# A change to a kernel

A Trainium2 kernel in raw Bass. Each change is traced through the code before it is run; then its result is given, and at the end why.

## The inputs

From the reference program:

~~~python
kernel_name = 'mk_prb_d1_jaxref_r4_0bb327'
_drawn_inputs = setup_inputs
def setup_inputs(seed: int=0):
    np.random.seed(seed)
    _w = jnp.asarray
    def _L0_attn_setup():
        import jax, jax.numpy as jnp
        import numpy as np
        H = 16
        SEG = 512
        DIL = 8
        BLOCK_M = 64
        key = jax.random.key(seed)
        k1, k2, k3 = jax.random.split(key, 3)
        B, M, D = (2, 2048, 256)
        x = jax.random.normal(k1, (B, M, D), dtype=jnp.float32)
        Wqkv = jax.random.normal(k2, (3 * D, D), dtype=jnp.float32) * 0.02
        Wout = jax.random.normal(k3, (D, D), dtype=jnp.float32) * 0.02
        return {'x': x, 'Wqkv': Wqkv, 'Wout': Wout}
    _L0_attn_in = _L0_attn_setup()
    def _L0_ffn_setup():
        import jax, jax.numpy as jnp
        import numpy as np
        HIDDEN = 256
        INTER = 1024
        key = jax.random.key(seed)
        k1, k2, k3, k4, k5 = jax.random.split(key, 5)
        hidden_states = jax.random.normal(k1, (4, 512, HIDDEN), dtype=jnp.float32)
        W1 = jax.random.normal(k2, (HIDDEN, INTER), dtype=jnp.float32) * (1.0 / np.sqrt(HIDDEN))
        b1 = jax.random.normal(k3, (INTER,), dtype=jnp.float32) * 0.02
        W2 = jax.random.normal(k4, (INTER, HIDDEN), dtype=jnp.float32) * (1.0 / np.sqrt(INTER))
        b2 = jax.random.normal(k5, (HIDDEN,), dtype=jnp.float32) * 0.02
        return {'hidden_states': hidden_states, 'W1': W1, 'b1': b1, 'W2': W2, 'b2': b2}
    _L0_ffn_in = _L0_ffn_setup()
    _d = {'L0_attn_x': _L0_attn_in['x'], 'L0_attn_Wqkv': _L0_attn_in['Wqkv'], 'L0_attn_Wout': _L0_attn_in['Wout'], 'L0_ffn_W1': _L0_ffn_in['W1'], 'L0_ffn_b1': _L0_ffn_in['b1'], 'L0_ffn_W2': _L0_ffn_in['W2'], 'L0_ffn_b2': _L0_ffn_in['b2']}
    _x0 = _d['L0_attn_x']
    _d['L0_attn_x'] = jax.random.normal(jax.random.fold_in(jax.random.key(seed), 1), (16, 1024, 256), dtype=_x0.dtype)
    del _x0
    return _d
def setup_inputs(seed=0):
    import zlib
    import numpy as np
    out = dict(_drawn_inputs(seed))
    spreads = {}
    factors = {'L0_attn_Wqkv': 5.357, 'L0_attn_Wout': 5.332, 'L0_ffn_b1': 4.93, 'L0_ffn_b2': 3.541}
    for name, (base, spread) in spreads.items():
        noise = np.random.default_rng([zlib.crc32(name.encode()), seed]).standard_normal(out[name].shape)
        drawn = base * np.exp(spread * noise) if base else spread * noise
        out[name] = jnp.asarray(drawn.astype(out[name].dtype))
    for name, factor in factors.items():
        out[name] = (out[name] * factor).astype(out[name].dtype)
    return out
~~~

## The kernel

This version passes the check below. Parts that the changes do not touch are left out, as marked.

~~~python
from contextlib import ExitStack
import concourse.bass as bass
from concourse import mybir
F32 = mybir.dt.float32
F32R = mybir.dt.float32r
ALU = mybir.AluOpType
ACT = mybir.ActivationFunctionType
AX = mybir.AxisListType
P = 128
H = 16
HD = 16
SEG = 512
DIL = 8
BLOCK_M = 64
KEYS = SEG // DIL
T = SEG // P
NB = SEG // BLOCK_M
PB = P // NB
PAIRS = H // 2
PW = 2 * HD
PR = 3 * PW
QUADS = 2
D = H * HD
DH = D // P
EPS = 1e-5
GUARD = 1e-10
def ln_attention_ffn(nc, x, wq_t, wkv_t, wout_t, w1, b1, w2, b2, out):
    NSEG = x.shape[0] * x.shape[1] // SEG
    INTER = w1.shape[1]
    NH = INTER // P
    SCALE = float(HD) ** -0.5
    HBUF = 4
    LAG = 2
    EARLY = 5
    RP = 4
    YB = 2
    PAIR_ORDER = [half * (PAIRS // 2) + j for j in range(PAIRS // 2) for half in range(DH)]
    PACKED = 16 * 6
    assert D == 256 and x.shape[2] == D and NSEG % 2 == 0 and NH == PAIRS and 2 * KEYS == P
    assert T == 4 and PB * NB == P
    x_rows = x.rearrange("b (s p t) d -> (b s) p t d", p=P, t=T)
    x_key_rows = x.rearrange("b (k i) d -> (b k) i d", i=DIL)[:, 0]
    out_rows = out.rearrange("b (s p t) d -> (b s) p t d", p=P, t=T)
    with ExitStack() as ctx:
        def sb(name, shape, dt):
            return ctx.enter_context(nc.sbuf_tensor(name, shape, dt))
        def sem(name):
            return ctx.enter_context(nc.semaphore(name))
        identity = sb("identity", [P, P], F32)
        k_mask_t = sb("k_mask_t", [P, P], F32)
        k_mask = sb("k_mask", [P, P], F32)
        head_ones = sb("head_ones", [P, PW], F32)
# ... lines 53 to 57 left out
        wkv = [sb(f"wkv_{n}", [P, DH, 2 * D], F32R) for n in ("hi", "lo")]
# ... lines 59 to 68 left out
        xn = sb("xn", [P, T, D], F32)
        xn_keys = sb("xn_keys", [P, D], F32)
        xt = [sb(f"xt_{n}", [P, 2, DH, SEG], F32R) for n in ("hi", "lo")]
        xkey = [sb(f"xkey_{n}", [P, DH, P], F32R) for n in ("hi", "lo")]
        q_part = [sb(f"q_{n}", [P, DH, SEG], F32R) for n in ("hi", "lo")]
        q_pack = sb("q_pack", [P, PAIRS, SEG], F32R)
        kv = sb("kv", [P, 2 * D], F32)
        v = sb("v", [P, 2, D], F32)
        k_full = sb("k_full", [P, 2, DH, P], F32)
        k_part = [sb(f"k_{n}", [P, DH, P], F32R) for n in ("hi", "lo")]
        k_pack = sb("k_pack", [P, PAIRS, P], F32R)
        s_max = sb("s_max", [P, PAIRS, NB], F32)
        w_exp = sb("w_exp", [P, PAIRS, SEG], F32)
        num = sb("num", [P, QUADS, SEG], F32)
        den = sb("den", [P, QUADS, SEG], F32)
# ... lines 84 to 92 left out
        wout_raw = y[:].rearrange("p a b c -> p (a b c)")[:, 3 * DH * D:].rearrange("p (c n) -> p c n", c=DH)
        def bank(name):
            return ctx.enter_context(nc.psum_tensor(name, [P, SEG], F32))
        misc = [bank(f"misc{i}") for i in range(2)]
        h_bank = [bank(f"h_bank{i}") for i in range(2)]
        s_bank = [bank(f"s_bank{i}") for i in range(2)]
        y_bank = [bank(f"y_bank{i}") for i in range(YB)]
        def key_banks(s):
            return (s_bank[0], s_bank[1]) if isinstance(s, int) and s == -2 else (misc[1], misc[0])
        const_loaded = sem("const_loaded")
        wqkv_loaded = sem("wqkv_loaded")
        w1_loaded = sem("w1_loaded")
# ... lines 105 to 108 left out
        masks_made = sem("masks_made")
        k_mask_psum = sem("k_mask_psum")
# ... lines 111 to 122 left out
        xkey_hi = sem("xkey_hi")
        xkey_lo = sem("xkey_lo")
        kv_psum = sem("kv_psum")
        kv_ready = sem("kv_ready")
        kt_psum = sem("kt_psum")
        k_ready = sem("k_ready")
        xt_psum = sem("xt_psum")
        xt_hi = sem("xt_hi")
        xt_lo = sem("xt_lo")
        q_psum = sem("q_psum")
        q_hi = sem("q_hi")
        q_lo = sem("q_lo")
        pair_packed = [sem(f"pair_packed{j}") for j in range(PAIRS // 2)]
        v_ready = sem("v_ready")
        k_hi = sem("k_hi")
        k_lo = sem("k_lo")
        s_psum = sem("s_psum")
        max_ready = sem("max_ready")
        s_shifted = sem("s_shifted")
        w_ready = sem("w_ready")
        pv_psum = sem("pv_psum")
        num_ready = sem("num_ready")
        den_ready = sem("den_ready")
# ... lines 146 to 157 left out
        def past(count):
            return max(count, 0) if isinstance(count, int) else count
        def iterations(eng, first_step, step):
            def fixed(s):
                step(s, s % 2, s >= 0, 0 <= s + 1 < NSEG, s + 2 < NSEG, s + 3 < NSEG)
# ... lines 163 to 170 left out
        def tiles(par):
            return T + 1 - par
        def tile_steps(s, ffn):
            if isinstance(s, int) and s == -1:
                return {i: i for i in range(LAG, EARLY)}, {i: i - LAG for i in range(LAG, EARLY)}
            if isinstance(s, int) and s == 0:
                return {LAG + 2 + i: EARLY + LAG + i for i in range(NH - EARLY - LAG)}, \
                       {LAG + 2 + i: EARLY - LAG + i for i in range(NH - EARLY)}
            if not ffn:
                return {}, {}
            return {i: i for i in range(LAG, NH)}, {i: i - LAG for i in range(LAG, NH)}
        def tail_tiles(s, attention):
            if isinstance(s, int) and s < 0:
                return 0, [(0, 1), (EARLY, EARLY + 1)][s + 2]
            return s + 1, (0, 1) if attention else ()
        splits = [(wkv_raw, wkv, wqkv_loaded, 32), (wq_raw, wq, wqkv_loaded, 32), (w1_raw, w1s, w1_loaded, 16),
                  (w2_raw, w2s, w2_loaded, 32), (wout_raw, wout, w2_loaded, 32)]
        def f32(tile):
            return tile.bitcast(F32)
        block = ctx.enter_context(nc.Block())
        @block.sync
        def _(sp):
            def load_x(seg, par):
                sp.dma_start(x_raw[:, par], x_rows[seg]).then_inc(x_loaded[par], 16)
            def load_keys(seg):
                sp.dma_start(x_keys[:], x_key_rows[bass.ds(seg * KEYS, P)]).then_inc(x_keys_loaded, 16)
            def first_step():
                load_keys(0)
                load_x(0, 0)
                sp.dma_start(wq_raw, wq_t.rearrange("(c p) n -> p c n", p=P)).then_inc(wqkv_loaded, 16)
                sp.dma_start(wkv_raw, wkv_t.rearrange("(c p) n -> p c n", p=P)).then_inc(wqkv_loaded, 16)
                sp.dma_start(w1_raw, w1.rearrange("(c p) n -> p c n", p=P)).then_inc(w1_loaded, 16)
                sp.dma_start(w2_raw, w2.rearrange("(c p) n -> p c n", p=P)).then_inc(w2_loaded, 16)
                sp.dma_start(wout_raw, wout_t.rearrange("(c p) n -> p c n", p=P)).then_inc(w2_loaded, 16)
                sp.dma_start(b1_cols[:], b1).then_inc(const_loaded, 16)
                sp.dma_start(b2_rows[:], b2.partition_broadcast(P)).then_inc(const_loaded, 16)
                load_x(1, 1)
                pack(-2)
            def pack(s):
                for j in range(PAIRS // 2):
                    if j == 0:
                        sp.wait_ge(k_hi, s + 3)
                        sp.wait_ge(k_lo, s + 3)
                    for r, part in enumerate((0, 0, 1)):
                        sp.dma_start(f32(k_pack[PW * r:PW * (r + 1), j::PAIRS // 2, :]),
                                     f32(k_part[part][PW * j:PW * (j + 1)])).then_inc(pair_packed[j], 16)
                    if j == 0:
                        sp.wait_ge(q_hi, (s + 3) * DH)
                        sp.wait_ge(q_lo, (s + 3) * DH)
                    for r, part in enumerate((0, 1, 0)):
                        sp.dma_start(f32(q_pack[PW * r:PW * (r + 1), j::PAIRS // 2, :]),
                                     f32(q_part[part][PW * j:PW * (j + 1)])).then_inc(pair_packed[j], 16)
            def step(s, par, ffn, attention, norm, load):
                if load:
                    sp.wait_ge(x_b2_ready, s + 2)
                    sp.wait_ge(xn_ready, s + 2)
                    load_x(s + 3, 1 - par)
                if load and par == 1:
                    sp.wait_ge(xn_keys_ready, s + 3)
                    load_keys(s + 3)
                if norm:
                    pack(s)
                if ffn:
                    sp.wait_ge(y_ready, (s + 1) * YB)
                    sp.dma_start(out_rows[s], y[:, par]).then_inc(y_stored[par], 16)
            iterations(sp, first_step, step)
            for par in range(2):
                sp.wait_ge(y_stored[par], 16 * (NSEG // 2))
        @block.gpsimd
        def _(pool):
            pool.memset(minus_half[:], -0.5).then_inc(consts_made, 1)
            pool.memset(eps[:], EPS).then_inc(consts_made, 1)
            pool.memset(identity[:], 0.0).then_inc(identity_zero, 1)
            pool.wait_ge(identity_zero, 1)
            pool.affine_select(out=identity[:], in_=identity[:], compare_op=ALU.not_equal, fill=1.0,
# ... lines 246 to 279 left out
            def step(s, par, ffn, attention, norm, load):
                first, _ = tile_steps(s, ffn)
                for i in range(LAG, NH):
                    if i in first:
                        hidden_lo(past(s), first[i])
                    if i == 2 and attention:
                        residual(s, par)
                    if i in (4, 6) and ffn:
                        attention_out(s, i // 2 - 2)
                    if i in (5, 7) and ffn:
                        attention_lo(s, i // 2 - 2, par)
                segment, tail = tail_tiles(s, attention)
                for i in tail:
                    hidden_lo(segment, i)
                if load:
                    inverse_deviation(s + 3, 1 - par)
            def first_step():
                inverse_deviation(0, 0)
                for i in range(LAG):
                    hidden_lo(0, i)
                inverse_deviation(1, 1)
            iterations(pool, first_step, step)
        @block.scalar
        def _(act):
            def split_hi(n):
                raw, parts, loaded, count = splits[n]
                act.wait_ge(loaded, count)
                act.copy(parts[0][:], raw).then_inc(w_hi, 1)
            def hidden(s, i):
                n = s * NH + i
                if isinstance(n, int) and n == 0:
                    act.wait_ge(const_loaded, 32)
                act.wait_ge(h_psum, n + 1)
                act.wait_ge(h_lo, past(n - HBUF + 1))
                act.wait_ge(h_used, past(n - HBUF + 1))
                act.activation(h_part[0][:, i % HBUF], h_bank[i % 2][:], ACT.Relu,
                               bias=b1_cols[:, i:i + 1]).then_inc(h_hi, 1)
                act.activation(h_full[:, i % HBUF], h_bank[i % 2][:], ACT.Relu,
                               bias=b1_cols[:, i:i + 1]).then_inc(h_ready, 1)
            def exponential(s, n):
                pair = PAIR_ORDER[n]
                act.wait_ge(s_shifted, (s + 1) * PAIRS + n + 1)
                act.activation(w_exp[:, pair], w_exp[:, pair], ACT.Exp).then_inc(w_ready, 1)
            def attention_hi(s, quad, par):
                act.wait_ge(att_ready, s * QUADS + quad + 1)
                act.wait_ge(y_psum, past((s - 1) * YB))
                act.copy(att_part[0][:, par, quad], att[:, quad]).then_inc(att_hi, 1)
            def attention_drain(s, quad):
                n = (s + 1) * QUADS + quad + 1
                act.wait_ge(pv_psum, n)
                act.wait_ge(att_ready, past(n - QUADS))
                act.copy(num[:, quad], misc[0][:]).then_inc(num_ready, 1)
                act.add(den[:, quad], misc[1][:], GUARD).then_inc(den_ready, 1)
            def keys_hi(s):
                act.wait_ge(xkey_psum, s + 4)
                act.wait_ge(kv_psum, past(s + 2))
                act.copy(xkey[0][:].rearrange("p c k -> p (c k)"),
                         key_banks(s)[0][:, 0:DH * P]).then_inc(xkey_hi, 2)
            def transposed_hi(s, par):
                act.wait_ge(h_psum, past((s + 1) * NH))
                for c in range(DH):
                    act.wait_ge(xt_psum, (s + 2) * DH + c + 1)
                    act.copy(xt[0][:, par, c], misc[c][:]).then_inc(xt_hi, 1)
            def queries_hi(s, m):
                act.wait_ge(q_psum, (s + 2) * DH + m + 1)
                act.copy(q_part[0][:, m], h_bank[m][:]).then_inc(q_hi, 1)
            def pair_keys_hi(s, par):
                act.wait_ge(k_ready, s + 3)
                act.copy(k_part[0][:], k_full[:, par]).then_inc(k_hi, 1)
            def first_step():
                for n in range(2):
                    split_hi(n)
                keys_hi(-2)
                transposed_hi(-2, 0)
                split_hi(2)
                queries_hi(-2, 0)
                pair_keys_hi(-2, 0)
                queries_hi(-2, 1)
                for n in range(3, len(splits)):
                    split_hi(n)
                for i in range(LAG):
                    hidden(0, i)
            def step(s, par, ffn, attention, norm, load):
                first, _ = tile_steps(s, ffn)
                for i in range(LAG, NH - 1):
                    if i == 3 and norm and par == 0:
                        keys_hi(s)
                    if attention:
                        exponential(s, i - LAG)
                    if i in first:
                        hidden(past(s), first[i])
                    if i == 5 and ffn:
                        attention_hi(s, 0, par)
                if norm:
                    transposed_hi(s, par)
                if NH - 1 in first:
                    hidden(s, NH - 1)
                if attention:
                    exponential(s, PAIRS - 3)
                if ffn:
                    attention_hi(s, 1, par)
                if attention:
                    exponential(s, PAIRS - 2)
                if norm:
                    pair_keys_hi(s, par)
                if attention:
                    exponential(s, PAIRS - 1)
                if norm:
                    for m in range(DH):
                        queries_hi(s, m)
                if attention:
                    attention_drain(s, 0)
                segment, tail = tail_tiles(s, attention)
                for i in tail:
                    hidden(segment, i)
                if attention:
                    attention_drain(s, 1)
            iterations(act, first_step, step)
        @block.vector
        def _(dve):
            def split_lo(n):
                raw, parts, loaded, count = splits[n]
                dve.wait_ge(loaded, count)
                dve.wait_ge(w_hi, n + 1)
                dve.tensor_tensor(parts[1][:], raw, f32(parts[0][:]), ALU.subtract).then_inc(w_lo, 1)
            dve.memset(k_mask_t[:], 0.0).then_inc(masks_zero, 1)
            dve.memset(head_ones[:], 0.0).then_inc(masks_zero, 1)
            dve.memset(v[:].rearrange("p s d -> p (s d)"), 0.0).then_inc(masks_zero, 1)
            dve.wait_ge(masks_zero, 3)
            for b in range(2):
                rows = slice(b * KEYS, (b + 1) * KEYS)
                dve.memset(k_mask_t[rows].rearrange("p (a b d) -> p a b d", b=2, d=HD)[:, :, b, :],
                           SCALE).then_inc(masks_made, 1)
                dve.memset(head_ones[rows, b * HD:(b + 1) * HD], 1.0).then_inc(masks_made, 1)
            dve.wait_ge(k_mask_psum, 1)
            dve.tensor_copy(k_mask[:], s_bank[1][:, 0:P]).then_inc(masks_made, 1)
            def statistics(s, par):
                dve.wait_ge(x_loaded[par], (s - par) * 8 + 16)
                for t in range(T):
                    op = dve.bn_stats(stats[:, t], x_raw[:, par, t])
                if par == 0:
                    dve.wait_ge(x_keys_loaded, s * 8 + 16)
                    op = dve.bn_stats(stats[:, T], x_keys[:])
                op.then_inc(stats_part, 1)
# ... lines 424 to 427 left out
            def statistics_done(s):
                dve.wait_ge(stats_part, s + 1)
                dve.wait_ge(var_ready, past(s))
            def normalise_keys(s):
                dve.wait_ge(stats_ready, s + 1)
                dve.wait_ge(rstd_ready, s + 1)
                dve.wait_ge(xkey_psum, past(s))
                dve.tensor_scalar(xn_keys[:], x_keys[:], mean_var[:, T, 0:1], rstd[:, T:T + 1],
                                  ALU.subtract, ALU.mult).then_inc(xn_keys_ready, 2)
            def keys_lo(s):
                dve.wait_ge(xkey_hi, s + 4)
                dve.tensor_tensor(xkey[1][:].rearrange("p c k -> p (c k)"), key_banks(s)[0][:, 0:DH * P],
                                  f32(xkey[0][:]).rearrange("p c k -> p (c k)"),
                                  ALU.subtract).then_inc(xkey_lo, 2)
            def drain_kv(s):
                dve.wait_ge(kv_psum, s + 4)
                dve.tensor_copy(kv[:], key_banks(s)[1][:]).then_inc(kv_ready, 2)
            def mask_k(s):
                dve.wait_ge(kt_psum, s + 4)
                kt = key_banks(s)[0][:, 0:DH * P].rearrange("p (c s k) -> p c s k", c=DH, s=2)
                for seg in range(2):
                    dve.tensor_tensor(k_full[:, seg].rearrange("p c (a k) -> p c a k", a=2),
                                      kt[:, :, seg].unsqueeze(2).to_broadcast([P, DH, 2, KEYS]),
                                      k_mask[:].rearrange("p (a k) -> p a k", a=2).unsqueeze(1).to_broadcast(
                                          [P, DH, 2, KEYS]), ALU.mult).then_inc(k_ready, 1)
            def normalise(s, par):
                dve.wait_ge(stats_ready, s + 1)
                dve.wait_ge(rstd_ready, s + 1)
                dve.wait_ge(xt_psum, past(s * DH))
                for t in range(T):
                    op = dve.tensor_scalar(xn[:, t], x_raw[:, par, t], mean_var[:, t, 0:1], rstd[:, t:t + 1],
                                           ALU.subtract, ALU.mult)
                op.then_inc(xn_ready, 1)
            def shift_scores(s, n):
                pair = PAIR_ORDER[n]
                ps = s_bank[n % 2][:].rearrange("p (t n i) -> p t n i", t=T, n=NB)
                dve.wait_ge(s_psum, (s + 1) * PAIRS + n + 1)
                dve.tensor_reduce(s_max[:, pair], ps.rearrange("p t n i -> p n t i"), AX.XY,
                                  ALU.max).then_inc(max_ready, 1)
                if n == 0:
                    dve.wait_ge(pv_psum, past((s + 1) * QUADS))
                dve.wait_ge(max_ready, (s + 1) * PAIRS + n + 1)
                top = s_max[:, pair].unsqueeze(1).unsqueeze(3).to_broadcast([P, T, NB, PB])
                dve.tensor_tensor(w_exp[:, pair].rearrange("p (t n i) -> p t n i", t=T, n=NB), ps, top,
                                  ALU.subtract).then_inc(s_shifted, 1)
            def invert_den(s, part):
                quad, n = part // (RP // QUADS), part % (RP // QUADS)
                columns = slice(n * SEG * QUADS // RP, (n + 1) * SEG * QUADS // RP)
                dve.wait_ge(den_ready, s * QUADS + quad + 1)
                dve.reciprocal(den[:, quad, columns], den[:, quad, columns]).then_inc(rden_ready, 1)
            def transposed_lo(s, par):
                for c in range(DH):
                    dve.wait_ge(xt_hi, (s + 2) * DH + c + 1)
                    dve.tensor_tensor(xt[1][:, par, c], misc[c][:], f32(xt[0][:, par, c]),
                                      ALU.subtract).then_inc(xt_lo, 1)
            def finish_projections(s, par):
                dve.wait_ge(k_hi, s + 3)
                dve.tensor_tensor(k_part[1][:], k_full[:, par], f32(k_part[0][:]), ALU.subtract).then_inc(k_lo, 1)
                for m in range(DH):
                    dve.wait_ge(q_hi, (s + 2) * DH + m + 1)
                    dve.tensor_tensor(q_part[1][:, m], h_bank[m][:], f32(q_part[0][:, m]),
                                      ALU.subtract).then_inc(q_lo, 1)
                dve.wait_ge(kv_ready, s + 3)
                dve.wait_ge(pv_psum, past((s + 1) * QUADS))
                for a in range(2):
                    dve.tensor_copy(
                        v[a * KEYS:(a + 1) * KEYS, par].rearrange("p (n a d) -> p n a d", a=2, d=HD)[:, :, a, :],
                        kv[par * KEYS:(par + 1) * KEYS, D:].rearrange("p (n a d) -> p n a d", a=2, d=HD)[:, :, a, :]
                    ).then_inc(v_ready, 1)
            def step(s, par, ffn, attention, norm, load):
                keys = norm and par == 0
                for n in range(PAIRS):
                    if n == 0 and keys:
                        normalise_keys(s + 2)
                    if n == 4 and keys:
                        drain_kv(s)
                    if n == 5 and keys:
                        mask_k(s)
                    if n == 6 and norm:
                        transposed_lo(s, par)
                    if attention:
                        shift_scores(s, n)
                    if n == 1 and norm:
                        normalise(s + 2, par)
                    if n == 1 and keys:
                        keys_lo(s)
                    if n in (2, 4) and ffn:
                        invert_den(s, RP // QUADS + n // 2 - 1)
                if norm:
                    finish_projections(s, par)
                if load:
                    statistics(s + 3, 1 - par)
                    statistics_done(s + 3)
                if attention:
                    invert_den(s + 1, 0)
                if load:
                    mean_variance(s + 3, 1 - par)
                if attention:
                    invert_den(s + 1, 1)
                if ffn:
                    dve.wait_ge(x_b2_ready, s + 1)
                    dve.wait_ge(y_stored[par], past((s - par) * 8))
                    for b in range(YB):
                        dve.wait_ge(y_psum, s * YB + b + 1)
                        dve.tensor_tensor(y[:, par, 2 * b:2 * b + 2],
                                          y_bank[b][:].rearrange("p (t d) -> p t d", t=2),
                                          x_b2[:, par, 2 * b:2 * b + 2], ALU.add).then_inc(y_ready, 1)
# ... lines 535 to 555 left out
        def _(pe):
            def three_products(ps, pairs, start, stop, alone=True):
                for c, (stationary, moving) in enumerate(pairs):
                    for n, (a, b) in enumerate(((0, 0), (0, 1), (1, 0))):
                        mm = pe.matmul(ps, stationary[a], moving[b], start=start and c == 0 and n == 0,
                                       stop=stop and c == len(pairs) - 1 and n == 2, skip_group_check=not alone)
                return mm
# ... lines 563 to 577 left out
            def second_product(s, i):
                n = s * NH + i
                if isinstance(s, int) and s == 0 and i == 0:
                    pe.wait_ge(w_lo, len(splits))
                pe.wait_ge(h_hi, n + 1)
                pe.wait_ge(h_lo, n + 1)
                for t in range(T):
                    if i == 0 and t % 2 == 0:
                        pe.wait_ge(y_ready, past((s - 1) * YB + t // 2 + 1))
                    mm = three_products(y_bank[t // 2][:, (t % 2) * D:(t % 2 + 1) * D],
                                        [([h[:, i % HBUF, t * P:(t + 1) * P] for h in h_part],
                                          [w[:, i, :] for w in w2s])], i == 0 and t % 2 == 0, False, alone=False)
                mm.then_inc(h_used, 1)
            def output_product(s, par):
                pe.wait_ge(att_hi, (s + 1) * QUADS)
                pe.wait_ge(att_lo, (s + 1) * QUADS)
                for t in range(T):
                    mm = three_products(y_bank[t // 2][:, (t % 2) * D:(t % 2 + 1) * D],
                                        [([a[:, par, m, t * P:(t + 1) * P] for a in att_part],
                                          [w[:, m, :] for w in wout]) for m in range(DH)],
                                        False, t % 2 == 1, alone=False)
                    if t % 2 == 1:
                        mm.then_inc(y_psum, 1)
            def scores(s, n):
                pair = PAIR_ORDER[n]
                if n % 2 == 0:
                    pe.wait_ge(pair_packed[n // 2], (s + 2) * PACKED)
                pe.wait_ge(s_shifted, past((s + 1) * PAIRS + n - 1))
                pe.matmul(s_bank[n % 2][:], k_pack[0:PR, pair], q_pack[0:PR, pair], start=True,
                          stop=True).then_inc(s_psum, 1)
            def transpose_x(s, par):
                pe.wait_ge(xn_ready, s + 3)
                pe.wait_ge(num_ready, past((s + 1) * QUADS))
                pe.wait_ge(den_ready, past((s + 1) * QUADS))
                if par == 0 and not (isinstance(s, int) and s == -2):
                    pe.wait_ge(kv_ready, s + 4)
                    pe.wait_ge(k_ready, s + 4)
                for c in range(DH):
                    for t in range(T):
                        mm = pe.transpose(misc[c][:, t * P:(t + 1) * P], xn[:, t, c * P:(c + 1) * P], identity[:])
                    mm.then_inc(xt_psum, 1)
            def transpose_keys(s):
                pe.wait_ge(xn_keys_ready, s + 4)
                pe.wait_ge(den_ready, past((s + 1) * QUADS))
                for c in range(DH):
                    mm = pe.transpose(key_banks(s)[0][:, c * P:(c + 1) * P], xn_keys[:, c * P:(c + 1) * P], identity[:])
                mm.then_inc(xkey_psum, 2)
            def keys_values(s):
                if isinstance(s, int) and s == -2:
                    pe.wait_ge(w_lo, 1)
                pe.wait_ge(xkey_hi, s + 4)
                pe.wait_ge(xkey_lo, s + 4)
                pe.wait_ge(num_ready, past((s + 1) * QUADS))
                three_products(key_banks(s)[1][:], [([k[:, c] for k in xkey], [w[:, c] for w in wkv]) for c in range(DH)],
                               True, True).then_inc(kv_psum, 2)
            def transpose_k(s):
                pe.wait_ge(kv_ready, s + 4)
                for m in range(DH):
                    mm = pe.transpose(key_banks(s)[0][:, m * P:(m + 1) * P], kv[:, m * P:(m + 1) * P], identity[:])
                mm.then_inc(kt_psum, 2)
            def queries(s, par, m):
                if isinstance(s, int) and s == -2:
                    pe.wait_ge(w_lo, 2)
                pe.wait_ge(xt_hi, (s + 3) * DH)
                pe.wait_ge(xt_lo, (s + 3) * DH)
                if isinstance(s, int) and s == -1:
                    pe.wait_ge(h_ready, EARLY)
                else:
                    pe.wait_ge(h_ready, past(s * NH + NH - 1 + m))
                three_products(h_bank[m][:], [([w[:, c, m * P:(m + 1) * P] for w in wq],
                                               [x_[:, par, c] for x_ in xt]) for c in range(DH)],
                               True, True).then_inc(q_psum, 1)
            def weighted_values(s, quad, par, norm):
                pe.wait_ge(v_ready, (s + 2) * 2)
                pe.wait_ge(w_ready, (s + 1) * PAIRS + PAIRS - (QUADS - 1 - quad))
                if quad == 0 and norm:
                    pe.wait_ge(xt_lo, (s + 3) * DH)
                else:
                    pe.wait_ge(num_ready, (s + 1) * QUADS + quad)
                    pe.wait_ge(den_ready, (s + 1) * QUADS + quad)
                pairs = range(quad * PAIRS // QUADS, (quad + 1) * PAIRS // QUADS)
                for j, pair in enumerate(pairs):
                    pe.matmul(misc[0][PW * j:PW * (j + 1), :], v[:, 1 - par, PW * pair:PW * (pair + 1)],
                              w_exp[:, pair], start=True, stop=True)
                for j, pair in enumerate(pairs):
                    mm = pe.matmul(misc[1][PW * j:PW * (j + 1), :], head_ones[:], w_exp[:, pair],
                                   start=True, stop=True)
                mm.then_inc(pv_psum, 1)
            def step(s, par, ffn, attention, norm, load):
                first, second = tile_steps(s, ffn)
                if attention:
                    scores(s, 0)
                    scores(s, 1)
                for i in range(LAG, NH):
                    if i == 3 and norm and par == 0:
                        transpose_keys(s)
                    if i == 5 and norm and par == 0:
                        keys_values(s)
                    if i == 6 and norm and par == 0:
                        transpose_k(s)
                    if i == NH - 1 and norm:
                        transpose_x(s, par)
                    if i in first:
                        first_product(past(s), first[i], par if ffn else 1 - par)
                    if attention and i > LAG:
                        scores(s, i - 1)
                    if i in second:
                        second_product(past(s), second[i])
                if ffn:
                    second_product(s, NH - 2)
                if attention:
                    scores(s, NH - 1)
                if norm:
                    for m in range(DH):
                        queries(s, par, m)
                if ffn:
                    second_product(s, NH - 1)
                if attention:
                    weighted_values(s, 0, par, norm)
                segment, tail = tail_tiles(s, attention)
                for i in tail:
                    first_product(segment, i, 1 - par if attention else par, norm)
                if attention:
                    weighted_values(s, 1, par, norm)
                if ffn:
                    output_product(s, par)
            pe.wait_ge(consts_made, 3)
            pe.wait_ge(masks_made, 4)
            pe.transpose(s_bank[1][:, 0:P], k_mask_t[:], identity[:]).then_inc(k_mask_psum, 1)
            def first_step():
                transpose_keys(-2)
                transpose_x(-2, 0)
                keys_values(-2)
                queries(-2, 0, 0)
                transpose_k(-2)
                queries(-2, 0, 1)
                for i in range(LAG):
                    first_product(0, i, 0)
            iterations(pe, first_step, step)
def kernel(L0_attn_x, L0_attn_Wqkv, L0_attn_Wout, L0_ffn_W1, L0_ffn_b1, L0_ffn_W2, L0_ffn_b2):
# ... lines 718 to 733 left out
    args = [nc.dram_tensor(name, a.shape, mybir.dt.from_np(a.dtype), kind="ExternalInput").ap()
            for name, a in arrays.items()]
    out = nc.dram_tensor("out", arrays["x"].shape, F32, kind="ExternalOutput").ap()
# ... lines 737 to 740 left out
~~~

## The check

Each version is built for the chip and then run in the instruction-level simulator with its race detector on. The run must end, and the outputs must be finite and agree with the reference within bounds. A version can fail by a data race, a semaphore race, a deadlock, NaN or inf, wrong values, a read of memory that it has not written, or a refusal by the build. The simulator fills memory that was never written with NaN and refuses most reads of bytes that still belong to an earlier tile. The race detector takes semaphore waits and drains, with what follows from them, as order. Queue order serves between TensorE's matmuls and transposes, except in the row-tile case below; on another engine it does not order a compute instruction's write after an earlier compute instruction's read, whatever the distance. It also counts as data races, when nothing orders them, two engines on one PSUM bank and 32-partition quadrant, reads included; two matmuls from different row tiles of one tiling mode into one bank and quadrant; and two Pool instructions in which different Q7 cores both read or both write the same 16 partitions, the cores being counted from each operand's start partition. A wait on an engine's compute instruction covers its earlier compute instructions. Most reads of SBUF or PSUM bytes last written under another tensor's name are refused, padding included.

## Change 1, to the kernel above

~~~diff
--- before.py
+++ after.py
@@ -34,8 +34,7 @@
     EARLY = 5
     RP = 4
     YB = 2
-    PAIR_ORDER = [half * (PAIRS // 2) + j for j in range(PAIRS // 2) for half in range(DH)]
-    PACKED = 16 * 6
+    GROUP = PAIRS // DH
     assert D == 256 and x.shape[2] == D and NSEG % 2 == 0 and NH == PAIRS and 2 * KEYS == P
     assert T == 4 and PB * NB == P
     x_rows = x.rearrange("b (s p t) d -> (b s) p t d", p=P, t=T)
@@ -71,12 +70,10 @@
         xt = [sb(f"xt_{n}", [P, 2, DH, SEG], F32R) for n in ("hi", "lo")]
         xkey = [sb(f"xkey_{n}", [P, DH, P], F32R) for n in ("hi", "lo")]
         q_part = [sb(f"q_{n}", [P, DH, SEG], F32R) for n in ("hi", "lo")]
-        q_pack = sb("q_pack", [P, PAIRS, SEG], F32R)
         kv = sb("kv", [P, 2 * D], F32)
         v = sb("v", [P, 2, D], F32)
         k_full = sb("k_full", [P, 2, DH, P], F32)
         k_part = [sb(f"k_{n}", [P, DH, P], F32R) for n in ("hi", "lo")]
-        k_pack = sb("k_pack", [P, PAIRS, P], F32R)
         s_max = sb("s_max", [P, PAIRS, NB], F32)
         w_exp = sb("w_exp", [P, PAIRS, SEG], F32)
         num = sb("num", [P, QUADS, SEG], F32)
@@ -93,12 +90,12 @@
         wout_raw = y[:].rearrange("p a b c -> p (a b c)")[:, 3 * DH * D:].rearrange("p (c n) -> p c n", c=DH)
         def bank(name):
             return ctx.enter_context(nc.psum_tensor(name, [P, SEG], F32))
-        misc = [bank(f"misc{i}") for i in range(2)]
         h_bank = [bank(f"h_bank{i}") for i in range(2)]
-        s_bank = [bank(f"s_bank{i}") for i in range(2)]
+        s_bank = [bank(f"s_bank{i}") for i in range(GROUP)]
+        xt_bank = s_bank[0:2]
+        pv_bank = [s_bank[2:4], s_bank[0:2]]
+        key_bank = (s_bank[3], s_bank[2])
         y_bank = [bank(f"y_bank{i}") for i in range(YB)]
-        def key_banks(s):
-            return (s_bank[0], s_bank[1]) if isinstance(s, int) and s == -2 else (misc[1], misc[0])
         const_loaded = sem("const_loaded")
         wqkv_loaded = sem("wqkv_loaded")
         w1_loaded = sem("w1_loaded")
@@ -132,7 +129,6 @@
         q_psum = sem("q_psum")
         q_hi = sem("q_hi")
         q_lo = sem("q_lo")
-        pair_packed = [sem(f"pair_packed{j}") for j in range(PAIRS // 2)]
         v_ready = sem("v_ready")
         k_hi = sem("k_hi")
         k_lo = sem("k_lo")
@@ -205,21 +201,6 @@
                 sp.dma_start(b1_cols[:], b1).then_inc(const_loaded, 16)
                 sp.dma_start(b2_rows[:], b2.partition_broadcast(P)).then_inc(const_loaded, 16)
                 load_x(1, 1)
-                pack(-2)
-            def pack(s):
-                for j in range(PAIRS // 2):
-                    if j == 0:
-                        sp.wait_ge(k_hi, s + 3)
-                        sp.wait_ge(k_lo, s + 3)
-                    for r, part in enumerate((0, 0, 1)):
-                        sp.dma_start(f32(k_pack[PW * r:PW * (r + 1), j::PAIRS // 2, :]),
-                                     f32(k_part[part][PW * j:PW * (j + 1)])).then_inc(pair_packed[j], 16)
-                    if j == 0:
-                        sp.wait_ge(q_hi, (s + 3) * DH)
-                        sp.wait_ge(q_lo, (s + 3) * DH)
-                    for r, part in enumerate((0, 1, 0)):
-                        sp.dma_start(f32(q_pack[PW * r:PW * (r + 1), j::PAIRS // 2, :]),
-                                     f32(q_part[part][PW * j:PW * (j + 1)])).then_inc(pair_packed[j], 16)
             def step(s, par, ffn, attention, norm, load):
                 if load:
                     sp.wait_ge(x_b2_ready, s + 2)
@@ -228,8 +209,6 @@
                 if load and par == 1:
                     sp.wait_ge(xn_keys_ready, s + 3)
                     load_keys(s + 3)
-                if norm:
-                    pack(s)
                 if ffn:
                     sp.wait_ge(y_ready, (s + 1) * YB)
                     sp.dma_start(out_rows[s], y[:, par]).then_inc(y_stored[par], 16)
@@ -317,9 +296,8 @@
                 act.activation(h_full[:, i % HBUF], h_bank[i % 2][:], ACT.Relu,
                                bias=b1_cols[:, i:i + 1]).then_inc(h_ready, 1)
             def exponential(s, n):
-                pair = PAIR_ORDER[n]
                 act.wait_ge(s_shifted, (s + 1) * PAIRS + n + 1)
-                act.activation(w_exp[:, pair], w_exp[:, pair], ACT.Exp).then_inc(w_ready, 1)
+                act.activation(w_exp[:, n], w_exp[:, n], ACT.Exp).then_inc(w_ready, 1)
             def attention_hi(s, quad, par):
                 act.wait_ge(att_ready, s * QUADS + quad + 1)
                 act.wait_ge(y_psum, past((s - 1) * YB))
@@ -328,18 +306,18 @@
                 n = (s + 1) * QUADS + quad + 1
                 act.wait_ge(pv_psum, n)
                 act.wait_ge(att_ready, past(n - QUADS))
-                act.copy(num[:, quad], misc[0][:]).then_inc(num_ready, 1)
-                act.add(den[:, quad], misc[1][:], GUARD).then_inc(den_ready, 1)
+                act.copy(num[:, quad], pv_bank[quad][0][:]).then_inc(num_ready, 1)
+                act.add(den[:, quad], pv_bank[quad][1][:], GUARD).then_inc(den_ready, 1)
             def keys_hi(s):
                 act.wait_ge(xkey_psum, s + 4)
                 act.wait_ge(kv_psum, past(s + 2))
                 act.copy(xkey[0][:].rearrange("p c k -> p (c k)"),
-                         key_banks(s)[0][:, 0:DH * P]).then_inc(xkey_hi, 2)
+                         key_bank[0][:, 0:DH * P]).then_inc(xkey_hi, 2)
             def transposed_hi(s, par):
                 act.wait_ge(h_psum, past((s + 1) * NH))
                 for c in range(DH):
                     act.wait_ge(xt_psum, (s + 2) * DH + c + 1)
-                    act.copy(xt[0][:, par, c], misc[c][:]).then_inc(xt_hi, 1)
+                    act.copy(xt[0][:, par, c], xt_bank[c][:]).then_inc(xt_hi, 1)
             def queries_hi(s, m):
                 act.wait_ge(q_psum, (s + 2) * DH + m + 1)
                 act.copy(q_part[0][:, m], h_bank[m][:]).then_inc(q_hi, 1)
@@ -362,14 +340,14 @@
             def step(s, par, ffn, attention, norm, load):
                 first, _ = tile_steps(s, ffn)
                 for i in range(LAG, NH - 1):
-                    if i == 3 and norm and par == 0:
-                        keys_hi(s)
                     if attention:
                         exponential(s, i - LAG)
                     if i in first:
                         hidden(past(s), first[i])
                     if i == 5 and ffn:
                         attention_hi(s, 0, par)
+                if norm and par == 0:
+                    keys_hi(s)
                 if norm:
                     transposed_hi(s, par)
                 if NH - 1 in first:
@@ -412,7 +390,7 @@
                            SCALE).then_inc(masks_made, 1)
                 dve.memset(head_ones[rows, b * HD:(b + 1) * HD], 1.0).then_inc(masks_made, 1)
             dve.wait_ge(k_mask_psum, 1)
-            dve.tensor_copy(k_mask[:], s_bank[1][:, 0:P]).then_inc(masks_made, 1)
+            dve.tensor_copy(k_mask[:], s_bank[2][:, 0:P]).then_inc(masks_made, 1)
             def statistics(s, par):
                 dve.wait_ge(x_loaded[par], (s - par) * 8 + 16)
                 for t in range(T):
@@ -436,15 +414,15 @@
                                   ALU.subtract, ALU.mult).then_inc(xn_keys_ready, 2)
             def keys_lo(s):
                 dve.wait_ge(xkey_hi, s + 4)
-                dve.tensor_tensor(xkey[1][:].rearrange("p c k -> p (c k)"), key_banks(s)[0][:, 0:DH * P],
+                dve.tensor_tensor(xkey[1][:].rearrange("p c k -> p (c k)"), key_bank[0][:, 0:DH * P],
                                   f32(xkey[0][:]).rearrange("p c k -> p (c k)"),
                                   ALU.subtract).then_inc(xkey_lo, 2)
             def drain_kv(s):
                 dve.wait_ge(kv_psum, s + 4)
-                dve.tensor_copy(kv[:], key_banks(s)[1][:]).then_inc(kv_ready, 2)
+                dve.tensor_copy(kv[:], key_bank[1][:]).then_inc(kv_ready, 2)
             def mask_k(s):
                 dve.wait_ge(kt_psum, s + 4)
-                kt = key_banks(s)[0][:, 0:DH * P].rearrange("p (c s k) -> p c s k", c=DH, s=2)
+                kt = key_bank[0][:, 0:DH * P].rearrange("p (c s k) -> p c s k", c=DH, s=2)
                 for seg in range(2):
                     dve.tensor_tensor(k_full[:, seg].rearrange("p c (a k) -> p c a k", a=2),
                                       kt[:, :, seg].unsqueeze(2).to_broadcast([P, DH, 2, KEYS]),
@@ -459,16 +437,15 @@
                                            ALU.subtract, ALU.mult)
                 op.then_inc(xn_ready, 1)
             def shift_scores(s, n):
-                pair = PAIR_ORDER[n]
-                ps = s_bank[n % 2][:].rearrange("p (t n i) -> p t n i", t=T, n=NB)
+                ps = s_bank[n % GROUP][:].rearrange("p (t n i) -> p t n i", t=T, n=NB)
                 dve.wait_ge(s_psum, (s + 1) * PAIRS + n + 1)
-                dve.tensor_reduce(s_max[:, pair], ps.rearrange("p t n i -> p n t i"), AX.XY,
+                dve.tensor_reduce(s_max[:, n], ps.rearrange("p t n i -> p n t i"), AX.XY,
                                   ALU.max).then_inc(max_ready, 1)
                 if n == 0:
                     dve.wait_ge(pv_psum, past((s + 1) * QUADS))
                 dve.wait_ge(max_ready, (s + 1) * PAIRS + n + 1)
-                top = s_max[:, pair].unsqueeze(1).unsqueeze(3).to_broadcast([P, T, NB, PB])
-                dve.tensor_tensor(w_exp[:, pair].rearrange("p (t n i) -> p t n i", t=T, n=NB), ps, top,
+                top = s_max[:, n].unsqueeze(1).unsqueeze(3).to_broadcast([P, T, NB, PB])
+                dve.tensor_tensor(w_exp[:, n].rearrange("p (t n i) -> p t n i", t=T, n=NB), ps, top,
                                   ALU.subtract).then_inc(s_shifted, 1)
             def invert_den(s, part):
                 quad, n = part // (RP // QUADS), part % (RP // QUADS)
@@ -478,7 +455,7 @@
             def transposed_lo(s, par):
                 for c in range(DH):
                     dve.wait_ge(xt_hi, (s + 2) * DH + c + 1)
-                    dve.tensor_tensor(xt[1][:, par, c], misc[c][:], f32(xt[0][:, par, c]),
+                    dve.tensor_tensor(xt[1][:, par, c], xt_bank[c][:], f32(xt[0][:, par, c]),
                                       ALU.subtract).then_inc(xt_lo, 1)
             def finish_projections(s, par):
                 dve.wait_ge(k_hi, s + 3)
@@ -496,23 +473,28 @@
                     ).then_inc(v_ready, 1)
             def step(s, par, ffn, attention, norm, load):
                 keys = norm and par == 0
-                for n in range(PAIRS):
-                    if n == 0 and keys:
-                        normalise_keys(s + 2)
-                    if n == 4 and keys:
-                        drain_kv(s)
-                    if n == 5 and keys:
-                        mask_k(s)
-                    if n == 6 and norm:
-                        transposed_lo(s, par)
+                for n in range(GROUP):
                     if attention:
                         shift_scores(s, n)
-                    if n == 1 and norm:
-                        normalise(s + 2, par)
-                    if n == 1 and keys:
-                        keys_lo(s)
-                    if n in (2, 4) and ffn:
-                        invert_den(s, RP // QUADS + n // 2 - 1)
+                if keys:
+                    normalise_keys(s + 2)
+                if norm:
+                    normalise(s + 2, par)
+                if ffn:
+                    invert_den(s, 2)
+                for n in range(GROUP, PAIRS):
+                    if attention:
+                        shift_scores(s, n)
+                if keys:
+                    keys_lo(s)
+                if norm:
+                    transposed_lo(s, par)
+                if keys:
+                    drain_kv(s)
+                if ffn:
+                    invert_den(s, 3)
+                if keys:
+                    mask_k(s)
                 if norm:
                     finish_projections(s, par)
                 if load:
@@ -598,42 +580,48 @@
                                         False, t % 2 == 1, alone=False)
                     if t % 2 == 1:
                         mm.then_inc(y_psum, 1)
-            def scores(s, n):
-                pair = PAIR_ORDER[n]
-                if n % 2 == 0:
-                    pe.wait_ge(pair_packed[n // 2], (s + 2) * PACKED)
-                pe.wait_ge(s_shifted, past((s + 1) * PAIRS + n - 1))
-                pe.matmul(s_bank[n % 2][:], k_pack[0:PR, pair], q_pack[0:PR, pair], start=True,
-                          stop=True).then_inc(s_psum, 1)
+            def scores(s, half, par):
+                pe.wait_ge(k_ready, s + 2 + par)
+                pe.wait_ge(k_hi, s + 2)
+                pe.wait_ge(k_lo, s + 2)
+                pe.wait_ge(q_hi, (s + 1) * DH + half + 1)
+                pe.wait_ge(q_lo, (s + 1) * DH + half + 1)
+                if half == 0:
+                    pe.wait_ge(num_ready, past((s + 1) * QUADS))
+                    pe.wait_ge(den_ready, past((s + 1) * QUADS))
+                else:
+                    pe.wait_ge(s_shifted, (s + 1) * PAIRS + GROUP)
+                for n, (a, b) in enumerate(((0, 0), (0, 1), (1, 0))):
+                    for j in range(GROUP):
+                        rows = slice(PW * j, PW * (j + 1))
+                        mm = pe.matmul(s_bank[j][:], k_part[a][rows, half], q_part[b][rows, half],
+                                       start=n == 0, stop=n == 2)
+                        if n == 2:
+                            mm.then_inc(s_psum, 1)
             def transpose_x(s, par):
                 pe.wait_ge(xn_ready, s + 3)
-                pe.wait_ge(num_ready, past((s + 1) * QUADS))
-                pe.wait_ge(den_ready, past((s + 1) * QUADS))
-                if par == 0 and not (isinstance(s, int) and s == -2):
-                    pe.wait_ge(kv_ready, s + 4)
-                    pe.wait_ge(k_ready, s + 4)
+                pe.wait_ge(s_shifted, past((s + 1) * PAIRS + GROUP + 2))
                 for c in range(DH):
                     for t in range(T):
-                        mm = pe.transpose(misc[c][:, t * P:(t + 1) * P], xn[:, t, c * P:(c + 1) * P], identity[:])
+                        mm = pe.transpose(xt_bank[c][:, t * P:(t + 1) * P], xn[:, t, c * P:(c + 1) * P], identity[:])
                     mm.then_inc(xt_psum, 1)
             def transpose_keys(s):
                 pe.wait_ge(xn_keys_ready, s + 4)
-                pe.wait_ge(den_ready, past((s + 1) * QUADS))
+                pe.wait_ge(s_shifted, past((s + 2) * PAIRS))
                 for c in range(DH):
-                    mm = pe.transpose(key_banks(s)[0][:, c * P:(c + 1) * P], xn_keys[:, c * P:(c + 1) * P], identity[:])
+                    mm = pe.transpose(key_bank[0][:, c * P:(c + 1) * P], xn_keys[:, c * P:(c + 1) * P], identity[:])
                 mm.then_inc(xkey_psum, 2)
             def keys_values(s):
                 if isinstance(s, int) and s == -2:
                     pe.wait_ge(w_lo, 1)
                 pe.wait_ge(xkey_hi, s + 4)
                 pe.wait_ge(xkey_lo, s + 4)
-                pe.wait_ge(num_ready, past((s + 1) * QUADS))
-                three_products(key_banks(s)[1][:], [([k[:, c] for k in xkey], [w[:, c] for w in wkv]) for c in range(DH)],
+                three_products(key_bank[1][:], [([k[:, c] for k in xkey], [w[:, c] for w in wkv]) for c in range(DH)],
                                True, True).then_inc(kv_psum, 2)
             def transpose_k(s):
                 pe.wait_ge(kv_ready, s + 4)
                 for m in range(DH):
-                    mm = pe.transpose(key_banks(s)[0][:, m * P:(m + 1) * P], kv[:, m * P:(m + 1) * P], identity[:])
+                    mm = pe.transpose(key_bank[0][:, m * P:(m + 1) * P], kv[:, m * P:(m + 1) * P], identity[:])
                 mm.then_inc(kt_psum, 2)
             def queries(s, par, m):
                 if isinstance(s, int) and s == -2:
@@ -650,43 +638,37 @@
             def weighted_values(s, quad, par, norm):
                 pe.wait_ge(v_ready, (s + 2) * 2)
                 pe.wait_ge(w_ready, (s + 1) * PAIRS + PAIRS - (QUADS - 1 - quad))
-                if quad == 0 and norm:
+                if quad == 1 and norm:
                     pe.wait_ge(xt_lo, (s + 3) * DH)
-                else:
-                    pe.wait_ge(num_ready, (s + 1) * QUADS + quad)
-                    pe.wait_ge(den_ready, (s + 1) * QUADS + quad)
                 pairs = range(quad * PAIRS // QUADS, (quad + 1) * PAIRS // QUADS)
                 for j, pair in enumerate(pairs):
-                    pe.matmul(misc[0][PW * j:PW * (j + 1), :], v[:, 1 - par, PW * pair:PW * (pair + 1)],
+                    pe.matmul(pv_bank[quad][0][PW * j:PW * (j + 1), :], v[:, 1 - par, PW * pair:PW * (pair + 1)],
                               w_exp[:, pair], start=True, stop=True)
                 for j, pair in enumerate(pairs):
-                    mm = pe.matmul(misc[1][PW * j:PW * (j + 1), :], head_ones[:], w_exp[:, pair],
+                    mm = pe.matmul(pv_bank[quad][1][PW * j:PW * (j + 1), :], head_ones[:], w_exp[:, pair],
                                    start=True, stop=True)
                 mm.then_inc(pv_psum, 1)
             def step(s, par, ffn, attention, norm, load):
                 first, second = tile_steps(s, ffn)
                 if attention:
-                    scores(s, 0)
-                    scores(s, 1)
+                    scores(s, 0, par)
                 for i in range(LAG, NH):
-                    if i == 3 and norm and par == 0:
+                    if i == 4 and attention:
+                        scores(s, 1, par)
+                    if i == NH - 1 and norm and par == 0:
                         transpose_keys(s)
-                    if i == 5 and norm and par == 0:
-                        keys_values(s)
-                    if i == 6 and norm and par == 0:
-                        transpose_k(s)
                     if i == NH - 1 and norm:
                         transpose_x(s, par)
                     if i in first:
                         first_product(past(s), first[i], par if ffn else 1 - par)
-                    if attention and i > LAG:
-                        scores(s, i - 1)
                     if i in second:
                         second_product(past(s), second[i])
+                if norm and par == 0:
+                    keys_values(s)
                 if ffn:
                     second_product(s, NH - 2)
-                if attention:
-                    scores(s, NH - 1)
+                if norm and par == 0:
+                    transpose_k(s)
                 if norm:
                     for m in range(DH):
                         queries(s, par, m)
@@ -703,7 +685,7 @@
                     output_product(s, par)
             pe.wait_ge(consts_made, 3)
             pe.wait_ge(masks_made, 4)
-            pe.transpose(s_bank[1][:, 0:P], k_mask_t[:], identity[:]).then_inc(k_mask_psum, 1)
+            pe.transpose(s_bank[2][:, 0:P], k_mask_t[:], identity[:]).then_inc(k_mask_psum, 1)
             def first_step():
                 transpose_keys(-2)
                 transpose_x(-2, 0)
~~~

### Trace

1. Hunks in order.
 - Constants: `PAIR_ORDER` and `PACKED` go, `GROUP = 4` comes.
 - SBUF: `q_pack` and `k_pack` are dropped.
 - PSUM: `misc` goes, `s_bank` has four banks. `xt_bank` is s_bank 0,1; `pv_bank[0]` is 2,3; `pv_bank[1]` is 0,1; `key_bank` is (3, 2).
 - SP: `pack` and semaphores `pair_packed` go.
 - ACT: natural pair index; drains read `pv_bank`; `keys_hi` moves behind the loop.
 - DVE: mask copy from s_bank[2]; `step` reordered, with `keys_lo`, `transposed_lo`, `drain_kv`, `invert_den(s, 3)`, `mask_k` after the eight shifts.
 - PE: `scores` by halves, with 32-row matmuls straight from `k_part`/`q_part`; new waits in the transposes; `weighted_values` loses its num/den waits, and its xt_lo wait moves to quad 1; key work is later in `step`.

2. Space and legality. PSUM is h 2 + s 4 + y 2 = 8 banks, which fits. SBUF shrinks. Each score matmul has 32 contraction rows at partition 0, 32, 64 or 96, 128 output partitions and 512 columns, one bank. Row tile j always goes to s_bank[j], so no two row tiles share a bank. `start` is on the first of the three products into each bank, so the accumulation is hi·hi + hi·lo + lo·hi as before. Pair n = 4·half + j matches rows 32j of chunk `half`, and `v` and `head_ones` use the same pair numbers. Values are right.

3. Are the operands of `scores(s, half)` ready? The step s-1 projections bring k_hi and k_lo to s+2 and q_hi to 2(s+2). Waits are s+2 and 2(s+1)+half+1: for s = -1, 1 and then 1, 2; for s = 0, 2 and 3, 4. They match chunk m = half.

4. Are `k_part` and `q_part` overwritten while read? `pair_keys_hi` writes k_part[0] after `exponential(s, 6)`, hence after s_psum 8(s+1)+7. The only score matmul still outstanding is j = 3 of the last product, with (a, b) = (1, 0), which reads k_part[1] and q_part[0]. The k_part[0] reads were earlier on the queue, and the Trainium skill's TensorE page says matmuls complete in program order. `queries_hi` follows `exponential(s, 7)`, and the DVE low parts follow shift 7. No overlap.

5. Do the four score banks get written early? Half 0 waits num_ready and den_ready 2(s+1), the last drains of step s-1, and k_ready s+2+par. At s = 1 that is 4, both masks of `mask_k(0)`. Half 1 waits s_shifted 8(s+1)+4. In the prologue, k_ready 2 covers s_bank[3] and the DVE reads before it, and xt_lo was awaited by `queries(-2, ...)`. The k_mask copy out of s_bank[2] precedes `keys_lo(-2)` on DVE, and `keys_values(-2)` waits xkey_lo. All ordered.

6. Transposes. `transpose_x` waits s_shifted 8(s+1)+6, which releases banks 0 and 1 after n = 4, 5. `transpose_keys` waits 8(s+2), which releases bank 3 and also bank 2 for `keys_values`. For s = 0 the figures are 14 and 16. Fine.

7. Can the new order deadlock? For s = 2, par 0: PE at i = 7 needs all shifts, which need `scores(s, 1)` at i = 4, already issued. ACT `keys_hi` needs that transpose; `transposed_hi` needs h_psum 24, given by first_product 7, whose bank ACT freed at i = 5 (other waits in it are left out). DVE `drain_kv` needs `keys_values`, reached after second_product 5. `invert_den(s, 3)` then runs, so the pool's quad 1 output and ACT's `attention_hi(s, 1)` can go on. Pool's hidden_lo 6 comes before `attention_out(s, 1)`, so second_product 6 and `transpose_k` are reached. No cycle in the printed lines.

8. `weighted_values` quad 0 writes banks 2 and 3 after w_ready 8(s+1)+7, which is exponential 6 only. Has shift 7 finished reading bank 3? With `norm`, `queries` waited xt_lo 2(s+3), and `transposed_lo` follows shift 7 on DVE. At s = 30, without `norm`, exponential 6 follows `attention_hi(s, 1)`, which waits att_ready 62; that leads to `invert_den(30, 3)` behind shift 7 if `attention_out`, left out, awaits the reciprocal it consumes. This one depends on that unseen wait.

9. Have the key-path readers finished with banks 2 and 3 by then? Bank 2: `transpose_k` waits kv_ready s+4, so `drain_kv` is done. Bank 3: `transpose_k(s)` writes `key_bank[0]`, and `mask_k(s)` reads it on DVE: `kt = key_bank[0][:, 0:DH * P]`. Its completion is visible only through k_ready or something later on DVE. Take s = 0, par 0, norm true. After `transpose_k(0)` PE issues:
 - `queries(0, 0, m)`: xt_hi 6, xt_lo 6, h_ready 7 and 8. `transposed_lo` precedes `mask_k` on DVE.
 - `second_product(0, 7)`: h_hi 8, h_lo 8. ACT's `hidden(past(s), first[i])` for tile 7 sits in the loop, before `pair_keys_hi`; the pool tile work has no printed tie to the mask.
 - `weighted_values(0, 0, ...)`: v_ready 4, supplied by `finish_projections(-1, 1)` (2 in the prologue, 4 after step -1); w_ready 15, supplied by exponential 6.

10. Does w_ready 15 carry the mask? ACT's order is exponential 5, `attention_hi(0, 1)`, exponential 6, `pair_keys_hi` (k_ready 3), exponential 7. The mask wait comes after exponential 6. `attention_hi` leads back at most to `invert_den(0, 3)`, which DVE issues before `mask_k(0)`. So neither path reaches it. Nothing orders the DVE read of s_bank[3] before the PE matmuls `pe.matmul(pv_bank[quad][1][PW * j:PW * (j + 1), :], head_ones[:], ...)` into s_bank[3].

11. Was this closed before? Formerly, from step 0 on, `transpose_x` with par 0 waited k_ready s+4 ahead of any later use of the shared banks. That wait is removed. The new k_ready wait in `scores` acts only in the next step. Quad 1 waits w_ready 16, behind `pair_keys_hi`, but it uses banks 0 and 1. The same gap recurs at every even s up to NSEG-4 or so with `norm`, in all quadrants.

12. Weighing. In time, `mask_k` probably ends well before, since twelve projection matmuls and a second product lie between, so values would likely be right. The check goes by semaphore order, however, and a PE write against a DVE read of one bank and the same bytes has none. The forecast is a data race on s_bank[3], first met in step 0 between `mask_k(0)` and quad 0 of `weighted_values`; no deadlock or build refusal is seen ahead of it.

Verdict before the run: it fails with a data race (chance of passing: 6 in 100).

### Result

The version failed with a data race.

~~~text
PsumBankConflict: PSUM bank conflict (core 0): PE WRITE(s_bank3) and the earlier DVE READ(s_bank3) both use PSUM bank 5, partitions 0-31, and nothing orders them: the earlier instruction is DVE instruction #115 and engine PE is only synchronized with DVE instructions through #113.
Prior Instruction I-1704 : DVE TensorTensor out=[dt.float32@k_full_set+256:[[512, 128], [1, 256]]] in=[dt.float32@s_bank3_set+64:[[512, 128], [128, 2], [0, 2], [1, 64]], dt.float32@k_mask_set:[[128, 128], [0, 2], [1, 128]]] op=AluOpType.mult  update:S[k_ready]++1
Current Instruction I-2687 :  PE Matmult out=[dt.float32@s_bank3_set:[[512, 32], [1, 512]]] in=[dt.float32@w_exp_set:[[4096, 128], [1, 512]], dt.float32@head_ones_set:[[32, 128], [1, 32]]] start_tensor_calc=True stop_tensor_calc=True tile_size=(128, 32) tile_position=(0, 0) 
~~~

## Trying a fix

Steps 9 to 11 found this. DVE #115 (I-1704) is the second half of `mask_k(0)`; PE's I-2687 is the first `head_ones` matmul of quad 0, tied only through #113, `invert_den(0, 3)`. Quad 0 must await k_ready 4, hence `s + 4`, where `norm` holds and `par` is 0.

~~~diff
--- before.py
+++ after.py
@@ -639,4 +639,6 @@
                 pe.wait_ge(v_ready, (s + 2) * 2)
                 pe.wait_ge(w_ready, (s + 1) * PAIRS + PAIRS - (QUADS - 1 - quad))
+                if quad == 0 and norm and par == 0:
+                    pe.wait_ge(k_ready, s + 4)
                 if quad == 1 and norm:
                     pe.wait_ge(xt_lo, (s + 3) * DH)
~~~

The wait puts both reads of `mask_k(s)` ahead of quad 0. They need only `transpose_k(s)`, which PE has already issued, and `invert_den(s, 3)`, so no cycle forms. At s = 28 the count is 32, the last one reached; at s = 30 `norm` is false and the wait is absent. The remaining risk is step 8: bank 3 at s = 30 likely rests on a left-out reciprocal wait in `attention_out`. Passing is likely. Chance of passing: 88 in 100.

The patched version passed the check.

The run confirms that the wait orders both mask reads before quad 0 and closes no cycle; the patched version was not run on a chip. The patch cures the fault and gives up only the overlap of `mask_k(s)` with quad 0 at even s. The remark on s = 30 rests on left-out lines.

## Why change 1 failed

The rule is the check's: two engines on one PSUM bank and 32-partition quadrant need an order made by semaphore waits or drains, with what follows from them, reads included. The Trainium skill's PSUM page says that hardware does not arbitrate an overlap. Before the change, from step 0 on, `transpose_x` at par 0 waited `k_ready` s + 4 ahead of any later use of the shared banks.

Whether the accesses would overlap on a chip, with 28 matmuls between `transpose_k(0)` and the conflicting write (12 of `queries`, 12 of `second_product(0, 7)`, 4 of quad 0 into `s_bank[2]`), is not run.

The trace in hindsight. The forecast before the first run was right. Steps 9 and 10 decided it, and both hold. Step 11 named the removed wait.

Step 8 left s = 30 resting on the unseen `attention_out`, and step 7 did not follow some waits of tile 7, whose lines are not printed. The patched version changes neither place and passes, which settles both for the checker. Step 4's overwrite question, closed by matmul completion order, also stands unchanged there. Step 12's guess that values would likely be right is not run.

To carry over. When PSUM banks are reassigned and a wait is dropped or moved, list for each access the earlier accesses, reads and writes, by another engine to the same bank and quadrant, and look for a chain of waits that leads back to each of them. A wait met by an instruction that its engine issues before it waits for that earlier access does not order the access by way of that later wait; another chain must do so.
